# Full four-phase kernel in hand-synchronised Bass: ternary weight quantisation, split-precision projections, differential attention and a gated feed-forward with two layer norms

A Trainium2 kernel in raw Bass, reviewed for correctness before it was run.

## The reference

~~~python
import numpy as np
import jax
import jax.numpy as jnp
def _softmax(x, axis=-1):
    return jax.nn.softmax(x, axis=axis)
def _gelu(x):
    return jax.nn.gelu(x, approximate=True)
def _silu(x):
    return jax.nn.silu(x)
def _sigmoid(x):
    return jax.nn.sigmoid(x)
def _layernorm(x, axis=-1, eps=1e-05):
    m = jnp.mean(x, axis=axis, keepdims=True)
    v = jnp.var(x, axis=axis, keepdims=True)
    return (x - m) / jnp.sqrt(v + eps)
def _scatter_add(tgt, idx, src, axis=0):
    return tgt.at[idx].add(src)
def _segment_sum(src, seg, n):
    return jax.ops.segment_sum(src, seg, n)
kernel_name = 'mk_seq_postln_d1_jaxref_r4_eefe30'
def setup_inputs(seed: int=0):
    np.random.seed(seed)
    _w = jnp.asarray
    def _L0_attn_setup():
        import jax, jax.numpy as jnp
        import numpy as np
        D_MODEL = 512
        NUM_HEADS = 16
        HEAD_DIM = D_MODEL // NUM_HEADS
        LAYER_IDX = 0
        NUM_LAYERS = 13
        REINIT_LAMBDA = 0.8
        def _heads(t, B, S):
            return t.reshape(B, S, NUM_HEADS, HEAD_DIM).transpose(0, 2, 1, 3)
        key = jax.random.key(seed)
        ks = jax.random.split(key, 8)
        B, S = (2, 512)
        x = jax.random.normal(ks[0], (B, S, D_MODEL), dtype=jnp.float32)
        init = 1.0 / np.sqrt(D_MODEL)
        def w(k):
            return jax.random.uniform(k, (D_MODEL, D_MODEL), dtype=jnp.float32, minval=-init, maxval=init)
        lam_init = REINIT_LAMBDA * ((LAYER_IDX + 1) / NUM_LAYERS)
        return {'x': x, 'q1_w': w(ks[1]), 'k1_w': w(ks[2]), 'q2_w': w(ks[3]), 'k2_w': w(ks[4]), 'v_w': w(ks[5]), 'o_w': w(ks[6]), 'lambda_param': jnp.full((NUM_HEADS,), lam_init, dtype=jnp.float32)}
    _L0_attn_in = _L0_attn_setup()
    def _L0_ffn_setup():
        import jax, jax.numpy as jnp
        import numpy as np
        D_MODEL = 512
        HIDDEN = int(2 * D_MODEL * 4 / 3)
        def ternary_quant(w):
            s = jnp.mean(jnp.abs(w))
            q = jnp.clip(jnp.round(w / s), -1.0, 1.0) * s
            return w + jax.lax.stop_gradient(q - w)
        key = jax.random.key(seed)
        k0, k1, k2, k3 = jax.random.split(key, 4)
        x = jax.random.normal(k0, (4, 1024, D_MODEL), dtype=jnp.float32)
        std_in = 1.0 / np.sqrt(D_MODEL)
        std_h = 1.0 / np.sqrt(HIDDEN)
        w1 = jax.random.uniform(k1, (HIDDEN, D_MODEL), jnp.float32, -std_in, std_in)
        w3 = jax.random.uniform(k2, (HIDDEN, D_MODEL), jnp.float32, -std_in, std_in)
        w2 = jax.random.uniform(k3, (D_MODEL, HIDDEN), jnp.float32, -std_h, std_h)
        return {'x': x, 'w1': w1, 'w3': w3, 'w2': w2}
    _L0_ffn_in = _L0_ffn_setup()
    _d = {'L0_attn_x': _L0_attn_in['x'], 'L0_attn_q1_w': _L0_attn_in['q1_w'], 'L0_attn_k1_w': _L0_attn_in['k1_w'], 'L0_attn_q2_w': _L0_attn_in['q2_w'], 'L0_attn_k2_w': _L0_attn_in['k2_w'], 'L0_attn_v_w': _L0_attn_in['v_w'], 'L0_attn_o_w': _L0_attn_in['o_w'], 'L0_attn_lambda_param': _L0_attn_in['lambda_param'], 'L0_ffn_w1': _L0_ffn_in['w1'], 'L0_ffn_w3': _L0_ffn_in['w3'], 'L0_ffn_w2': _L0_ffn_in['w2']}
    _x0 = _d['L0_attn_x']
    _d['L0_attn_x'] = jax.random.normal(jax.random.fold_in(jax.random.key(seed), 1), (2, 1024, 512), dtype=_x0.dtype)
    del _x0
    return _d
def reference(L0_attn_x, L0_attn_q1_w, L0_attn_k1_w, L0_attn_q2_w, L0_attn_k2_w, L0_attn_v_w, L0_attn_o_w, L0_attn_lambda_param, L0_ffn_w1, L0_ffn_w3, L0_ffn_w2):
    def _L0_attn_ref(x, q1_w, k1_w, q2_w, k2_w, v_w, o_w, lambda_param):
        import jax, jax.numpy as jnp
        import numpy as np
        D_MODEL = 512
        NUM_HEADS = 16
        HEAD_DIM = D_MODEL // NUM_HEADS
        LAYER_IDX = 0
        NUM_LAYERS = 13
        REINIT_LAMBDA = 0.8
        def _heads(t, B, S):
            return t.reshape(B, S, NUM_HEADS, HEAD_DIM).transpose(0, 2, 1, 3)
        B, S, _ = x.shape
        q1 = _heads(x @ q1_w.T, B, S)
        k1 = _heads(x @ k1_w.T, B, S)
        q2 = _heads(x @ q2_w.T, B, S)
        k2 = _heads(x @ k2_w.T, B, S)
        v = _heads(x @ v_w.T, B, S)
        scale = jnp.sqrt(jnp.float32(HEAD_DIM))
        attn1 = jax.nn.softmax(jnp.einsum('bhqd,bhkd->bhqk', q1, k1) / scale, axis=-1)
        attn2 = jax.nn.softmax(jnp.einsum('bhqd,bhkd->bhqk', q2, k2) / scale, axis=-1)
        lam = lambda_param.reshape(1, NUM_HEADS, 1, 1)
        out = jnp.einsum('bhqk,bhkd->bhqd', attn1 - lam * attn2, v)
        out = out.transpose(0, 2, 1, 3).reshape(B, S, D_MODEL)
        return out @ o_w.T
    def _L0_ffn_ref(x, w1, w3, w2):
        import jax, jax.numpy as jnp
        import numpy as np
        D_MODEL = 512
        HIDDEN = int(2 * D_MODEL * 4 / 3)
        def ternary_quant(w):
            s = jnp.mean(jnp.abs(w))
            q = jnp.clip(jnp.round(w / s), -1.0, 1.0) * s
            return w + jax.lax.stop_gradient(q - w)
        w1q = ternary_quant(w1)
        w3q = ternary_quant(w3)
        w2q = ternary_quant(w2)
        h1 = jnp.einsum('bsd,hd->bsh', x, w1q)
        h3 = jnp.einsum('bsd,hd->bsh', x, w3q)
        g = jax.nn.silu(h1) * h3
        return jnp.einsum('bsh,dh->bsd', g, w2q)
    x = L0_attn_x
    x = _layernorm(x + _L0_attn_ref(x, L0_attn_q1_w, L0_attn_k1_w, L0_attn_q2_w, L0_attn_k2_w, L0_attn_v_w, L0_attn_o_w, L0_attn_lambda_param), axis=-1)
    x = _layernorm(x + _L0_ffn_ref(x, L0_ffn_w1, L0_ffn_w3, L0_ffn_w2), axis=-1)
    return x
_drawn_inputs = setup_inputs
def setup_inputs(seed=0):
    import zlib
    import numpy as np
    out = dict(_drawn_inputs(seed))
    spreads = {'L0_attn_lambda_param': (0.0615384615957737, 0.6)}
    factors = {'L0_attn_q1_w': 8.0,
     'L0_attn_k1_w': 7.967,
     'L0_attn_q2_w': 8.0,
     'L0_attn_k2_w': 8.0,
     'L0_attn_v_w': 4.791,
     'L0_attn_o_w': 4.723}
    for name, (base, spread) in spreads.items():
        noise = np.random.default_rng([zlib.crc32(name.encode()), seed]).standard_normal(out[name].shape)
        drawn = base * np.exp(spread * noise) if base else spread * noise
        out[name] = jnp.asarray(drawn.astype(out[name].dtype))
    for name, factor in factors.items():
        out[name] = (out[name] * factor).astype(out[name].dtype)
    return out
~~~

## The kernel

A first version; none has passed the check yet.

The kernel computes one post-norm layer in four blocks: ternarise the feed-forward weights, project q/k/v, run the two-softmax attention, then do output projection, norm, gated FFN and norm. Projections and scores run on float32r operands split into high and low parts, the scores as one 96-row contraction of stacked (hi, hi, lo) against (hi, lo, hi). The FFN runs on fp16 high/low activation parts against exact -1/0/1 weights. Both softmaxes share one value product, through `mix = e0 - lam*Z1/Z2*e1` with division by `Z1` after it. Explicit semaphores software-pipeline 16 units per group, over 16 groups.

~~~python
from contextlib import ExitStack
import concourse.bass as bass
from concourse import mybir
F32 = mybir.dt.float32
F32R = mybir.dt.float32r
F16 = mybir.dt.float16
ALU = mybir.AluOpType
ACT = mybir.ActivationFunctionType
AX = mybir.AxisListType
P = 128
B, S, D = 2, 1024, 512
H, DH = 16, 32
HIDDEN = int(2 * D * 4 / 3)
T = B * S
KC = D // P
FC = -(-HIDDEN // P)
HP = FC * P
LAST = HIDDEN - (FC - 1) * P
G = P // DH
NG = H // G
QB = 512
NQB = S // QB
SC = S // P
HALF = 256
HT = HALF // P
NH2 = QB // HALF
UNITS = NH2 * G * HT
NGRP = B * NQB * NG
MATS = 4
EPS = 1e-5
SCORE_SCALE = float(DH) ** -0.5
XSCALE = 1024.0
GSCALE = 2.0 ** -24
def ternary_weights(nc, ctx, w1T, w3T, w2T, w13, w2, facs):
    sb, sem = scopes(nc, ctx)
    raw = sb("q_raw", [P, 3, FC * D], F32)
    tmp = sb("q_tmp", [P, HP * KC], F16)
    part = sb("q_part", [P, 3], F32)
    total = sb("q_total", [P, 3], F32)
    half = sb("q_half", [P, 6], F32)
    prod = sb("q_prod", [P, 1], F32)
    zeroed, loaded, summed, reduced, step, done = (sem(n) for n in ("q_zeroed", "q_loaded", "q_summed",
                                                                   "q_reduced", "q_step", "q_done"))
    r1, r3 = (raw[:, m, 0:KC * HIDDEN].rearrange("p (c f) -> p c f", c=KC) for m in (0, 1))
    r2 = raw[:, 2, :].rearrange("p (c d) -> p c d", c=FC)
    with nc.Block() as block:
        @block.sync
        def _(sp):
            sp.dma_start(r1, w1T.rearrange("(c p) f -> p c f", p=P)).then_inc(loaded, 16)
            sp.dma_start(r3, w3T.rearrange("(c p) f -> p c f", p=P)).then_inc(loaded, 16)
            sp.wait_ge(zeroed, 1)
            sp.dma_start(r2[:, 0:FC - 1, :], w2T[0:(FC - 1) * P, :].rearrange("(c p) d -> p c d", p=P)).then_inc(loaded, 16)
            sp.dma_start(r2[0:LAST, FC - 1, :], w2T[(FC - 1) * P:HIDDEN, :]).then_inc(loaded, 16)
        @block.gpsimd
        def _(pool):
            nc.gpsimd.memset(r2[:, FC - 1, :], 0.0).then_inc(zeroed, 1)
            pool.wait_ge(summed, 3)
            nc.gpsimd.partition_all_reduce(total[:], part[:], P, bass.bass_isa.ReduceOp.add).then_inc(reduced, 1)
        @block.vector
        def _(dve):
            dve.wait_ge(loaded, 64)
            for m, r in enumerate((r1, r3, r2)):
                nc.vector.tensor_reduce(part[:, m:m + 1], r, axis=AX.XY, op=ALU.add,
                                        apply_absolute_value=True).then_inc(summed, 1)
            dve.wait_ge(reduced, 1)
            inv = 1.0 / (HIDDEN * D)
            nc.vector.tensor_scalar(half[:, 0:3], total[:], inv * 0.5, None, ALU.mult).then_inc(step, 1)
            nc.vector.tensor_scalar(half[:, 3:6], total[:], inv * -0.5, None, ALU.mult).then_inc(step, 1)
            dve.wait_ge(step, 2)
            nc.vector.tensor_scalar(facs[:, 0:1], half[:, 0:1], 1.0 / XSCALE, None, ALU.mult).then_inc(step, 1)
            nc.vector.tensor_tensor(prod[:], half[:, 0:1], half[:, 1:2], ALU.mult).then_inc(step, 1)
            dve.wait_ge(step, 4)
            nc.vector.tensor_scalar(facs[:, 1:2], prod[:], half[:, 2:3], 4.0 / (XSCALE * XSCALE * GSCALE),
                                    ALU.mult, ALU.mult).then_inc(done, 1)
            t = tmp[:, 0:KC * HIDDEN].rearrange("p (c f) -> p c f", c=KC)
            t2 = tmp[:, 0:FC * D].rearrange("p (c d) -> p c d", c=FC)
            n = 4
            for m in (0, 1):
                nc.vector.memset(w13[:, m, :, HIDDEN:HP], 0.0).then_inc(done, 1)
            for m, r, below, out in ((0, r1, t, w13[:, 0, :, 0:HIDDEN]), (1, r3, t, w13[:, 1, :, 0:HIDDEN]),
                                     (2, r2, t2, w2[:])):
                nc.vector.tensor_scalar(below, r, half[:, 3 + m:4 + m], None, ALU.is_lt).then_inc(step, 1)
                n += 1
                dve.wait_ge(step, n)
                nc.vector.scalar_tensor_tensor(out, r, half[:, m:m + 1], below, ALU.is_gt,
                                               ALU.subtract).then_inc(step, 1)
                n += 1
                dve.wait_ge(step, n)
def scopes(nc, ctx):
    def sb(name, shape, dt):
        return ctx.enter_context(nc.sbuf_tensor(name, shape, dt))
    def sem(name):
        return ctx.enter_context(nc.semaphore(name))
    return sb, sem
def projections(nc, ctx, xT, wT, qk, vs, psum):
    sb, sem = scopes(nc, ctx)
    NW = 5
    w_raw = sb("p_w_raw", [P, 2, KC * D], F32)
    w_hi = sb("p_w_hi", [P, NW, KC, D], F32R)
    w_lo = sb("p_w_lo", [P, NW, KC, D], F32R)
    x_raw = sb("p_x_raw", [P, KC, S], F32)
    x_hi = sb("p_x_hi", [P, KC, S], F32R)
    x_lo = sb("p_x_lo", [P, KC, S], F32R)
    out_hi = sb("p_out_hi", [P, 2, D], F32R)
    out_lo = sb("p_out_lo", [P, 2, D], F32R)
    out_v = sb("p_out_v", [P, 2, D], F32)
    w_in = [sem(f"p_w_in{i}") for i in range(2)]
    x_in, w_split_hi, w_split_lo, x_split_hi, x_split_lo, product, got_hi, got_lo = (sem(n) for n in (
        "p_x_in", "p_w_split_hi", "p_w_split_lo", "p_x_split_hi", "p_x_split_lo", "p_product", "p_got_hi", "p_got_lo"))
    stored = [sem(f"p_stored{i}") for i in range(2)]
    NB = 4
    jobs = [("qk", m, mt, tb) for tb in range(S // D) for m in range(MATS) for mt in range(KC)]
    jobs += [("v", 0, 0, tt) for tt in range(SC)]
    NJ = len(jobs)
    with nc.Block() as block:
        @block.sync
        def _(sp):
            for w in range(NW):
                if w >= 2:
                    sp.wait_ge(w_split_lo, w - 1)
                sp.dma_start(w_raw[:, w % 2, :].rearrange("p (c d) -> p c d", c=KC),
                             wT[w].rearrange("(c p) d -> p c d", p=P)).then_inc(w_in[w % 2], 16)
            with sp.Fori(0, B) as b:
                sp.wait_ge(x_split_lo, b * KC)
                sp.dma_start(x_raw[:], xT[bass.ds(b, 1)].rearrange("a (c p) t -> p (a c) t", p=P)).then_inc(x_in, 16)
                for j, (kind, m, mt, tb) in enumerate(jobs):
                    sp.wait_ge(got_lo, b * NJ + j + 1)
                    if kind == "qk":
                        for part, stage in ((0, out_hi), (1, out_lo)):
                            dst = qk[bass.ds(b, 1), m, part, mt * P:(mt + 1) * P, tb * D:(tb + 1) * D]
                            sp.dma_start(dst.rearrange("a f t -> f (a t)"),
                                         stage[:, j % 2, :].bitcast(F32)).then_inc(stored[j % 2], 16)
                    else:
                        for c in range(2):
                            dst = vs[bass.ds(b, 1), tb * P:(tb + 1) * P, c * HALF:(c + 1) * HALF]
                            sp.dma_start(dst.rearrange("a t f -> t (a f)"),
                                         out_v[:, j % 2, c * HALF:(c + 1) * HALF]).then_inc(stored[j % 2], 16)
            for i in range(2):
                sp.wait_ge(stored[i], B * NJ // 2 * 32)
        @block.scalar
        def _(act):
            for w in range(NW):
                act.wait_ge(w_in[w % 2], 16 * (w // 2 + 1))
                nc.scalar.activation(w_hi[:, w].rearrange("p c d -> p (c d)"), w_raw[:, w % 2, :],
                                     ACT.Copy).then_inc(w_split_hi, 1)
            with act.Fori(0, B) as b:
                act.wait_ge(x_in, b * 16 + 16)
                act.wait_ge(product, b * NJ)
                for c in range(KC):
                    nc.scalar.activation(x_hi[:, c, :], x_raw[:, c, :], ACT.Copy).then_inc(x_split_hi, 1)
                for j, (kind, m, mt, tb) in enumerate(jobs):
                    act.wait_ge(product, b * NJ + j + 1)
                    act.wait_ge(stored[j % 2], b * (NJ // 2 * 32) + j // 2 * 32)
                    if kind == "v":
                        nc.scalar.activation(out_v[:, j % 2, 0:HALF], psum[:, j % NB, 0:HALF], ACT.Copy).then_inc(got_hi, 1)
                    else:
                        nc.scalar.activation(out_hi[:, j % 2, :], psum[:, j % NB, :], ACT.Copy,
                                             scale=SCORE_SCALE if m % 2 == 0 else 1.0).then_inc(got_hi, 1)
        @block.vector
        def _(dve):
            for w in range(NW):
                dve.wait_ge(w_split_hi, w + 1)
                nc.vector.tensor_tensor(w_lo[:, w].rearrange("p c d -> p (c d)"), w_raw[:, w % 2, :],
                                        w_hi[:, w].rearrange("p c d -> p (c d)").bitcast(F32), ALU.subtract).then_inc(w_split_lo, 1)
            with dve.Fori(0, B) as b:
                dve.wait_ge(product, b * NJ)
                for c in range(KC):
                    dve.wait_ge(x_split_hi, b * KC + c + 1)
                    nc.vector.tensor_tensor(x_lo[:, c, :], x_raw[:, c, :], x_hi[:, c, :].bitcast(F32),
                                            ALU.subtract).then_inc(x_split_lo, 1)
                for j, (kind, m, mt, tb) in enumerate(jobs):
                    dve.wait_ge(got_hi, b * NJ + j + 1)
                    if kind == "v":
                        nc.vector.tensor_copy(out_v[:, j % 2, HALF:D], psum[:, j % NB, HALF:D]).then_inc(got_lo, 1)
                    else:
                        nc.vector.scalar_tensor_tensor(out_lo[:, j % 2, :], psum[:, j % NB, :],
                                                       SCORE_SCALE if m % 2 == 0 else 1.0,
                                                       out_hi[:, j % 2, :].bitcast(F32), ALU.mult, ALU.subtract).then_inc(got_lo, 1)
        @block.tensor
        def _(pe):
            pe.wait_ge(w_split_lo, NW)
            with pe.Fori(0, B) as b:
                for j, (kind, m, mt, tb) in enumerate(jobs):
                    if j == 0:
                        pe.wait_ge(x_split_lo, b * KC + KC)
                    if j >= NB:
                        pe.wait_ge(got_lo, b * NJ + j - NB + 1)
                    else:
                        pe.wait_ge(got_lo, b * NJ)
                    n = 0
                    for xp, wp in ((x_hi, w_hi), (x_hi, w_lo), (x_lo, w_hi)):
                        for c in range(KC):
                            if kind == "qk":
                                lhsT, rhs = wp[:, m, c, mt * P:(mt + 1) * P], xp[:, c, tb * D:(tb + 1) * D]
                            else:
                                lhsT, rhs = xp[:, c, tb * P:(tb + 1) * P], wp[:, MATS, c, :]
                            last = nc.tensor.matmul(psum[:, j % NB, :], lhsT, rhs, start=n == 0, stop=n == 3 * KC - 1)
                            n += 1
                    last.then_inc(product, 1)
def attention(nc, ctx, lam, qk, vs, oT, ident, psum):
    sb, sem = scopes(nc, ctx)
    k_st = sb("k_st", [3 * DH, G, 2, S], F32R)
    q_st = sb("q_st", [3 * DH, G, 2, QB], F32R)
    v_st = sb("v_st", [P, SC, P], F32)
    e = sb("e", [P, 2, 2, S], F32)
    mix = sb("mix", [P, 2, S], F32)
    mixT = sb("mixT", [P, NH2, SC, G, HALF], F32)
    nmax = sb("nmax", [P, 2, 2], F32)
    sums = sb("sums", [P, UNITS, 2], F32)
    rsum = sb("rsum", [P, UNITS, 2], F32)
    coef = sb("coef", [P, UNITS], F32)
    ratio = sb("ratio", [P, UNITS], F32)
    ones = sb("ones", [P, P], F32)
    nlam = sb("nlam", [P, NGRP * G], F32)
    nlam4 = sb("nlam4", [P, G], F32)
    lam_raw = sb("lam_raw", [P, H], F32)
    rep = sb("rep", [P, HT, G, DH], F32)
    rT = sb("rT", [P, HALF], F32)
    o_out = sb("o_out", [P, 2, HALF], F32)
    score_bank = [psum[:, 2 * a:2 * a + 2, :] for a in range(2)]
    flip_bank = [psum[:, 4 + i, :] for i in range(2)]
    pv_bank = psum[:, 6, 0:HALF]
    r_bank = psum[:, 7, 0:HALF]
    stack_in = [sem(f"a_stack_in{h}") for h in range(G)]
    scored = [sem(f"a_scored{a}") for a in range(2)]
    maxed = [sem(f"a_maxed{a}") for a in range(2)]
    exped = [sem(f"a_exped{a}") for a in range(2)]
    v_in, inverted, weighted, combined, flipped, evacuated, pv_done, rep_ready, rep_flipped, rT_ready, o_ready, lam_in, lam_step = (
        sem("a_" + n) for n in ("v_in", "inverted", "weighted", "combined", "flipped", "evacuated", "pv_done", "rep_ready",
                                "rep_flipped", "rT_ready", "o_ready", "lam_in", "lam_step"))
    stored = [sem(f"a_stored{i}") for i in range(2)]
    divided = sem("a_divided")
    def unit(u):
        half, rest = divmod(u, G * HT)
        return half, rest // HT, rest % HT
    def load_stacks(sp, i, h):
        b, tb, g = i // (NQB * NG), (i // NG) % NQB, i % NG
        for a in range(2):
            for slot, part in enumerate((0, 0, 1)):
                src = qk[bass.ds(b, 1), 2 * a, part, bass.ds(g * P + h * DH, DH), bass.ds(tb * QB, QB)]
                sp.dma_start(q_st[slot * DH:(slot + 1) * DH, h, a, :].bitcast(F32),
                             src.rearrange("a f t -> f (a t)")).then_inc(stack_in[h], 16)
            for slot, part in enumerate((0, 1, 0)):
                src = qk[bass.ds(b, 1), 2 * a + 1, part, bass.ds(g * P + h * DH, DH), :]
                sp.dma_start(k_st[slot * DH:(slot + 1) * DH, h, a, :].bitcast(F32),
                             src.rearrange("a f t -> f (a t)")).then_inc(stack_in[h], 16)
    def store_out(sp, i, half):
        sp.wait_ge(o_ready, 2 * i + half + 1)
        dst = oT[bass.ds((i % NG) * P, P), bass.ds((i // NG) * QB + half * HALF, HALF)]
        sp.dma_start(dst, o_out[:, half, :]).then_inc(stored[half], 16)
    def load_v(sp, i):
        sp.wait_ge(pv_done, 2 * i)
        b, g = i // (NQB * NG), i % NG
        sp.dma_start(v_st[:], vs[bass.ds(b, 1), :, bass.ds(g * P, P)].rearrange("a (c p) f -> p (a c) f", p=P)).then_inc(v_in, 16)
    with nc.Block() as block:
        @block.sync
        def _(sp):
            sp.dma_start(lam_raw[:], lam.partition_broadcast(P)).then_inc(lam_in, 16)
            for h in range(G):
                load_stacks(sp, 0, h)
            with sp.Fori(0, NGRP - 1) as i:
                load_v(sp, i)
                for h in range(G):
                    sp.wait_ge(scored[1], UNITS * i + UNITS // 2 + HT * (h + 1))
                    load_stacks(sp, i + 1, h)
                    if h == 1:
                        store_out(sp, i, 0)
                store_out(sp, i, 1)
            load_v(sp, NGRP - 1)
            store_out(sp, NGRP - 1, 0)
            store_out(sp, NGRP - 1, 1)
            for half in range(2):
                sp.wait_ge(stored[half], 16 * NGRP)
        @block.gpsimd
        def _(pool):
            pool.wait_ge(lam_in, 16)
            for r in range(NGRP * G // H):
                nc.gpsimd.tensor_scalar(nlam[:, r * H:(r + 1) * H], lam_raw[:], -1.0, 1.0, ALU.mult, ALU.mult).then_inc(lam_step, 1)
            nc.gpsimd.memset(ones[:], 1.0).then_inc(lam_step, 1)
            base = NGRP * G // H + 1
            pool.wait_ge(lam_step, base)
            with pool.Fori(0, NGRP) as i:
                pool.wait_ge(weighted, UNITS * i)
                nc.gpsimd.tensor_tensor(nlam4[:], nlam[:, bass.ds(i * G, G)], ones[:, 0:G], ALU.mult).then_inc(lam_step, 1)
                pool.wait_ge(lam_step, i + base + 1)
                for u in range(UNITS):
                    half, h, qt = unit(u)
                    pool.wait_ge(inverted, UNITS * i + u + 1)
                    nc.gpsimd.tensor_tensor(ratio[:, u:u + 1], sums[:, u, 0:1], rsum[:, u, 1:2], ALU.mult).then_inc(divided, 1)
                    pool.wait_ge(divided, UNITS * i + u + 1)
                    nc.gpsimd.tensor_tensor(coef[:, u:u + 1], ratio[:, u:u + 1], nlam4[:, h:h + 1], ALU.mult).then_inc(weighted, 1)
                    if u % (UNITS // 2) == UNITS // 2 - 1:
                        pool.wait_ge(rep_flipped, 2 * i + half)
                        src = rsum[:, half * G * HT:(half + 1) * G * HT, 0].rearrange("p (h q) -> p h q", h=G)
                        for q in range(HT):
                            last = nc.gpsimd.tensor_tensor(rep[:, q], src[:, :, q].unsqueeze(2).to_broadcast([P, G, DH]),
                                                           ones[:].rearrange("p (h d) -> p h d", d=DH), ALU.mult)
                        last.then_inc(rep_ready, 1)
        def act_unit(act, i, u, first):
            half, h, qt = unit(u)
            n = UNITS * i + u
            for a in range(2):
                act.wait_ge(maxed[a], n + 1)
                if not (first and u < 2):
                    act.wait_ge(combined, n - 1)
                nc.scalar.activation(e[:, a, u % 2, :], score_bank[a].rearrange("p b k -> p (b k)"), ACT.Exp,
                                     bias=nmax[:, a, u % 2:u % 2 + 1],
                                     accum_out=sums[:, u, a:a + 1]).then_inc(exped[a], 1)
        def act_evacuate(act, i, u, first):
            if first and u < 2:
                return
            m = (u - 2) % UNITS
            half, h, qt = unit(m)
            n = UNITS * i + u - 2
            if m % (UNITS // 2) == 0 and not first:
                act.wait_ge(pv_done, 2 * i + half - 1)
            for t in range(2):
                act.wait_ge(flipped, 2 * n + t + 1)
                nc.scalar.activation(mixT[:, half, t * 4:t * 4 + 4, h, qt * P:(qt + 1) * P],
                                     flip_bank[t].rearrange("p (c q) -> p c q", q=P), ACT.Copy).then_inc(evacuated, 1)
        def act_half(act, hn):
            act.wait_ge(rep_flipped, hn + 1)
            act.wait_ge(o_ready, hn)
            nc.scalar.activation(rT[:], r_bank, ACT.Copy).then_inc(rT_ready, 1)
        @block.scalar
        def _(act):
            def step(i, first):
                for u in range(UNITS):
                    act_unit(act, i, u, first)
                    act_evacuate(act, i, u, first)
                    if u == 3 and not first:
                        act_half(act, 2 * i - 1)
                    if u == 3 + UNITS // 2:
                        act_half(act, 2 * i)
            step(0, True)
            with act.Fori(1, NGRP) as i:
                step(i, False)
            for u in range(2):
                act_evacuate(act, NGRP, u, False)
            act_half(act, 2 * NGRP - 1)
        def combine(dve, i, u, first):
            if first and u == 0:
                return
            m = (u - 1) % UNITS
            n = UNITS * i + u - 1
            dve.wait_ge(weighted, n + 1)
            if not (first and u < 3):
                dve.wait_ge(flipped, 2 * (n - 1))
            nc.vector.scalar_tensor_tensor(mix[:, m % 2, :], e[:, 1, m % 2, :], coef[:, m:m + 1], e[:, 0, m % 2, :],
                                           ALU.mult, ALU.add).then_inc(combined, 1)
        def invert(dve, i, u, first):
            if first and u == 0:
                return
            m = (u - 1) % UNITS
            for a in range(2):
                dve.wait_ge(exped[a], UNITS * i + u)
            nc.vector.reciprocal(rsum[:, m, :], sums[:, m, :]).then_inc(inverted, 1)
        @block.vector
        def _(dve):
            def out(hn, half, stores):
                dve.wait_ge(pv_done, hn + 1)
                dve.wait_ge(rT_ready, hn + 1)
                dve.wait_ge(stored[half], stores)
                nc.vector.tensor_tensor(o_out[:, half, :], pv_bank, rT[:], ALU.mult).then_inc(o_ready, 1)
            def step(i, first):
                for u in range(UNITS):
                    n = UNITS * i + u
                    for a in range(2):
                        dve.wait_ge(scored[a], n + 1)
                        nc.vector.tensor_reduce(nmax[:, a, u % 2:u % 2 + 1], score_bank[a], axis=AX.XY, op=ALU.max,
                                                negate=True).then_inc(maxed[a], 1)
                        if a == 0:
                            invert(dve, i, u, first)
                    combine(dve, i, u, first)
                    if u == 3 and not first:
                        out(2 * i - 1, 1, 16 * (i - 1))
                    if u == 3 + UNITS // 2:
                        out(2 * i, 0, 16 * i)
            step(0, True)
            with dve.Fori(1, NGRP) as i:
                step(i, False)
            invert(dve, NGRP, 0, False)
            combine(dve, NGRP, 0, False)
            out(2 * NGRP - 1, 1, 16 * (NGRP - 1))
        def flip(pe, i, u, first):
            if first and u < 2:
                return
            m = (u - 2) % UNITS
            n = UNITS * i + u - 2
            pe.wait_ge(combined, n + 1)
            for c in range(SC):
                t = c // 4
                if c % 4 == 0 and not (first and u == 2):
                    pe.wait_ge(evacuated, 2 * (n - 1) + t + 1)
                last = nc.tensor.transpose(flip_bank[t][:, (c % 4) * P:(c % 4 + 1) * P],
                                           mix[:, m % 2, c * P:(c + 1) * P], ident[:])
                if c % 4 == 3:
                    last.then_inc(flipped, 1)
        def values(pe, i, half, nfirst):
            hn = 2 * i + half
            pe.wait_ge(evacuated, UNITS * (hn + 1))
            pe.wait_ge(v_in, 16 * i + 16)
            if not nfirst:
                pe.wait_ge(o_ready, hn)
            for c in range(SC):
                for h in range(G):
                    last = nc.tensor.matmul(pv_bank[h * DH:(h + 1) * DH, :], v_st[:, c, h * DH:(h + 1) * DH],
                                            mixT[:, half, c, h, :], start=c == 0, stop=c == SC - 1)
            last.then_inc(pv_done, 1)
            pe.wait_ge(rep_ready, hn + 1)
            if not nfirst:
                pe.wait_ge(rT_ready, hn)
            for q in range(HT):
                last = nc.tensor.transpose(r_bank[:, q * P:(q + 1) * P], rep[:, q].rearrange("p h d -> p (h d)"), ident[:])
            last.then_inc(rep_flipped, 1)
        @block.tensor
        def _(pe):
            def step(i, first):
                for u in range(UNITS):
                    half, h, qt = unit(u)
                    n = UNITS * i + u
                    if half == 0 and qt == 0:
                        pe.wait_ge(stack_in[h], 16 * 12 * i + 16 * 12)
                    for a in range(2):
                        if not (first and u == 0):
                            pe.wait_ge(exped[a], n)
                        for kb in range(S // 512):
                            last = nc.tensor.matmul(score_bank[a][:, kb, :],
                                                    q_st[:, h, a, half * HALF + qt * P:half * HALF + (qt + 1) * P],
                                                    k_st[:, h, a, kb * 512:(kb + 1) * 512], start=True, stop=True)
                        last.then_inc(scored[a], 1)
                    flip(pe, i, u, first)
                    if u == 2 and not first:
                        values(pe, i - 1, 1, False)
                    if u == 2 + UNITS // 2:
                        values(pe, i, 0, first)
            step(0, True)
            with pe.Fori(1, NGRP) as i:
                step(i, False)
            for u in range(2):
                flip(pe, NGRP, u, False)
            values(pe, NGRP - 1, 1, False)
def feed_forward(nc, ctx, x, oT, woT, w13, w2, facs, ident, out, psum):
    sb, sem = scopes(nc, ctx)
    TT = QB // P
    NBLK = T // QB
    wo_raw = sb("f_wo_raw", [P, KC, D], F32)
    wo_hi = sb("f_wo_hi", [P, KC, D], F32R)
    wo_lo = sb("f_wo_lo", [P, KC, D], F32R)
    o_raw = sb("f_o_raw", [P, KC, QB], F32)
    o_hi = sb("f_o_hi", [P, KC, QB], F32R)
    o_lo = sb("f_o_lo", [P, KC, QB], F32R)
    res = sb("f_res", [P, TT, D], F32)
    y = sb("f_y", [P, TT, D], F32)
    z = sb("f_z", [P, TT, D], F32)
    stats = sb("f_stats", [P, TT, 6], F32)
    pause = sb("f_pause", [P, 1], F32)
    mv = sb("f_mv", [P, 2, TT, 2], F32)
    rstd = sb("f_rstd", [P, 2, TT], F32)
    consts = sb("f_consts", [P, 1], F32)
    y_hi = sb("f_y_hi", [P, KC, QB], F16)
    y_lo = sb("f_y_lo", [P, KC, QB], F16)
    th = sb("f_th", [P, 2, QB], F32)
    gated = sb("f_gated", [P, 2, QB], F32)
    g_hi = sb("f_g_hi", [P, FC, QB], F16)
    g_lo = sb("f_g_lo", [P, FC, QB], F16)
    (w_in, x_in, w_hi_ok, w_lo_ok, o_hi_ok, o_lo_ok, projected, stat, powed, normed, dve_step, flipped, y_hi_ok, y_lo_ok,
     hidden, tanhed, gate_ok, g_hi_ok, g_lo_ok, down, stored, const_ok, hidden_used) = (sem("f_" + n) for n in (
         "w_in", "x_in", "w_hi_ok", "w_lo_ok", "o_hi_ok", "o_lo_ok", "projected", "stat", "powed", "normed", "dve_step",
         "flipped", "y_hi_ok", "y_lo_ok", "hidden", "tanhed", "gate_ok", "g_hi_ok", "g_lo_ok", "down", "stored", "const_ok", "hidden_used"))
    with nc.Block() as block:
        @block.sync
        def _(sp):
            sp.dma_start(wo_raw[:], woT.rearrange("(c p) d -> p c d", p=P)).then_inc(w_in, 16)
            with sp.Fori(0, NBLK) as k:
                sp.wait_ge(stat, 2 * TT * k)
                sp.dma_start(o_raw[:], oT[:, bass.ds(k * QB, QB)].rearrange("(c p) t -> p c t", p=P)).then_inc(x_in, 16)
                sp.dma_start(res[:], x[bass.ds(k * QB, QB), :].rearrange("(c p) d -> p c d", p=P)).then_inc(x_in, 16)
                for tt in range(TT):
                    sp.wait_ge(normed, 2 * TT * k + TT + tt + 1)
                    sp.dma_start(out[bass.ds(k * QB + tt * P, P), :], z[:, tt, :]).then_inc(stored, 16)
            sp.wait_ge(stored, 16 * TT * NBLK)
        @block.gpsimd
        def _(pool):
            nc.gpsimd.memset(consts[:], -0.5).then_inc(const_ok, 1)
            pool.wait_ge(const_ok, 1)
            with pool.Fori(0, NBLK) as k:
                for ln in range(2):
                    for tt in range(TT):
                        pool.wait_ge(stat, 2 * TT * k + TT * ln + tt + 1)
                        nc.gpsimd.tensor_tensor(rstd[:, ln, tt:tt + 1], mv[:, ln, tt, 1:2], consts[:], ALU.pow).then_inc(powed, 1)
                    if ln == 0:
                        for f in range(FC):
                            pool.wait_ge(g_hi_ok, FC * k + f + 1)
                            nc.gpsimd.tensor_tensor(g_lo[:, f, :], gated[:, f % 2, :], g_hi[:, f, :], ALU.subtract).then_inc(g_lo_ok, 1)
        def gate_copy(act, k, f):
            act.wait_ge(gate_ok, FC * k + f + 1)
            act.wait_ge(down, TT * k)
            nc.scalar.activation(g_hi[:, f, :], gated[:, f % 2, :], ACT.Copy).then_inc(g_hi_ok, 1)
        @block.scalar
        def _(act):
            act.wait_ge(w_in, 16)
            nc.scalar.activation(wo_hi[:].rearrange("p c d -> p (c d)"), wo_raw[:].rearrange("p c d -> p (c d)"), ACT.Copy).then_inc(w_hi_ok, 1)
            with act.Fori(0, NBLK) as k:
                act.wait_ge(x_in, 32 * k + 32)
                act.wait_ge(projected, TT * k)
                nc.scalar.activation(o_hi[:].rearrange("p c d -> p (c d)"), o_raw[:].rearrange("p c d -> p (c d)"), ACT.Copy).then_inc(o_hi_ok, 1)
                for c in range(KC):
                    act.wait_ge(flipped, KC * k + c + 1)
                    act.wait_ge(hidden, 2 * FC * k)
                    nc.scalar.activation(y_hi[:, c, :], psum[:, c % 2, :], ACT.Copy, scale=XSCALE).then_inc(y_hi_ok, 1)
                for f in range(FC):
                    act.wait_ge(hidden, 2 * FC * k + 2 * f + 1)
                    act.wait_ge(gate_ok, FC * k + f - 1) if f >= 2 else act.wait_ge(gate_ok, FC * k)
                    nc.scalar.activation(th[:, f % 2, :], psum[:, 2 + 2 * (f % 2), :], ACT.Tanh, scale=facs[:, 0:1]).then_inc(tanhed, 1)
                    if f >= 1:
                        gate_copy(act, k, f - 1)
                gate_copy(act, k, FC - 1)
        @block.vector
        def _(dve):
            dve.wait_ge(w_hi_ok, 1)
            nc.vector.tensor_tensor(wo_lo[:], wo_raw[:], wo_hi[:].bitcast(F32), ALU.subtract).then_inc(w_lo_ok, 1)
            def moments(ln, tt, base, count):
                dve.wait_ge(dve_step, base + 1)
                nc.vector.bn_stats(stats[:, tt, :], z[:, tt, :]).then_inc(dve_step, 1)
                dve.wait_ge(dve_step, base + 2)
                nc.vector.memset(pause[:], 0.0)
                nc.vector.bn_aggr(mv[:, ln, tt, :], stats[:, tt, :]).then_inc(dve_step, 1)
                dve.wait_ge(dve_step, base + 3)
                nc.vector.tensor_scalar(mv[:, ln, tt, 1:2], mv[:, ln, tt, 1:2], EPS, None, ALU.add).then_inc(stat, 1)
            def normalise(ln, tt, dst, count):
                dve.wait_ge(powed, count)
                nc.vector.tensor_scalar(dst, z[:, tt, :], mv[:, ln, tt, 0:1], rstd[:, ln, tt:tt + 1], ALU.subtract,
                                        ALU.mult).then_inc(normed, 1)
            with dve.Fori(0, NBLK) as k:
                dve.wait_ge(o_hi_ok, k + 1)
                dve.wait_ge(projected, TT * k)
                nc.vector.tensor_tensor(o_lo[:], o_raw[:], o_hi[:].bitcast(F32), ALU.subtract).then_inc(o_lo_ok, 1)
                for tt in range(TT):
                    dve.wait_ge(projected, TT * k + tt + 1)
                    dve.wait_ge(stored, 16 * TT * k)
                    nc.vector.tensor_tensor(z[:, tt, :], psum[:, 6 + tt % 2, :], res[:, tt, :], ALU.add).then_inc(dve_step, 1)
                    moments(0, tt, 6 * TT * k + 3 * tt, 0)
                    if tt:
                        normalise(0, tt - 1, y[:, tt - 1, :], 2 * TT * k + tt)
                normalise(0, TT - 1, y[:, TT - 1, :], 2 * TT * k + TT)
                for c in range(KC):
                    dve.wait_ge(y_hi_ok, KC * k + c + 1)
                    nc.vector.scalar_tensor_tensor(y_lo[:, c, :], psum[:, c % 2, :], XSCALE, y_hi[:, c, :], ALU.mult,
                                                   ALU.subtract).then_inc(y_lo_ok, 1)
                for f in range(FC):
                    dve.wait_ge(tanhed, FC * k + f + 1)
                    if f >= 2:
                        dve.wait_ge(g_lo_ok, FC * k + f - 1)
                    else:
                        dve.wait_ge(g_lo_ok, FC * k)
                    nc.vector.scalar_tensor_tensor(gated[:, f % 2, :], th[:, f % 2, :], 1.0, psum[:, 2 + 2 * (f % 2), :],
                                                   ALU.add, ALU.mult).then_inc(hidden_used, 1)
                    dve.wait_ge(hidden, 2 * FC * k + 2 * f + 2)
                    dve.wait_ge(hidden_used, FC * k + f + 1)
                    nc.vector.scalar_tensor_tensor(gated[:, f % 2, :], gated[:, f % 2, :], GSCALE, psum[:, 3 + 2 * (f % 2), :],
                                                   ALU.mult, ALU.mult).then_inc(gate_ok, 1)
                for tt in range(TT):
                    dve.wait_ge(down, TT * k + tt + 1)
                    nc.vector.scalar_tensor_tensor(z[:, tt, :], psum[:, 6 + tt % 2, :], facs[:, 1:2], y[:, tt, :], ALU.mult,
                                                   ALU.add).then_inc(dve_step, 1)
                    moments(1, tt, 6 * TT * k + 3 * (TT + tt), 0)
                    if tt:
                        normalise(1, tt - 1, z[:, tt - 1, :], 2 * TT * k + TT + tt)
                normalise(1, TT - 1, z[:, TT - 1, :], 2 * TT * k + 2 * TT)
        @block.tensor
        def _(pe):
            pe.wait_ge(w_lo_ok, 1)
            with pe.Fori(0, NBLK) as k:
                pe.wait_ge(o_lo_ok, k + 1)
                for tt in range(TT):
                    if tt >= 2:
                        pe.wait_ge(dve_step, 6 * TT * k + 3 * (tt - 2) + 1)
                    else:
                        pe.wait_ge(dve_step, 6 * TT * k)
                    n = 0
                    for op, wp in ((o_hi, wo_hi), (o_hi, wo_lo), (o_lo, wo_hi)):
                        for c in range(KC):
                            last = nc.tensor.matmul(psum[:, 6 + tt % 2, :], op[:, c, tt * P:(tt + 1) * P], wp[:, c, :],
                                                    start=n == 0, stop=n == 3 * KC - 1)
                            n += 1
                    last.then_inc(projected, 1)
                pe.wait_ge(normed, 2 * TT * k + TT)
                for c in range(KC):
                    pe.wait_ge(y_lo_ok, KC * k + c - 1) if c >= 2 else pe.wait_ge(y_lo_ok, KC * k)
                    for tt in range(TT):
                        last = nc.tensor.transpose(psum[:, c % 2, tt * P:(tt + 1) * P], y[:, tt, c * P:(c + 1) * P], ident[:])
                    last.then_inc(flipped, 1)
                pe.wait_ge(y_lo_ok, KC * k + KC)
                for f in range(FC):
                    pe.wait_ge(gate_ok, FC * k + f - 1) if f >= 2 else pe.wait_ge(gate_ok, FC * k)
                    for m in range(2):
                        n = 0
                        for part in (y_hi, y_lo):
                            for c in range(KC):
                                last = nc.tensor.matmul(psum[:, 2 + m + 2 * (f % 2), :], w13[:, m, c, f * P:(f + 1) * P],
                                                        part[:, c, :], start=n == 0, stop=n == 2 * KC - 1)
                                n += 1
                        last.then_inc(hidden, 1)
                pe.wait_ge(g_lo_ok, FC * k + FC)
                for tt in range(TT):
                    if tt >= 2:
                        pe.wait_ge(dve_step, 6 * TT * k + 3 * (TT + tt - 2) + 1)
                    n = 0
                    for part in (g_hi, g_lo):
                        for f in range(FC):
                            last = nc.tensor.matmul(psum[:, 6 + tt % 2, :], part[:, f, tt * P:(tt + 1) * P], w2[:, f, :],
                                                    start=n == 0, stop=n == 2 * FC - 1)
                            n += 1
                    last.then_inc(down, 1)
def build(nc, x, xT, wT, woT, lam, w1T, w3T, w2T, out):
    qk = nc.dram_tensor("qk_parts", [B, MATS, 2, D, S], F32, kind="Internal").ap()
    vs = nc.dram_tensor("v_rows", [B, S, D], F32, kind="Internal").ap()
    oT = nc.dram_tensor("o_T", [D, T], F32, kind="Internal").ap()
    with ExitStack() as whole:
        sb, sem = scopes(nc, whole)
        psum = whole.enter_context(nc.psum_tensor("psum", [P, 8, 512], F32))
        w13 = sb("w13", [P, 2, KC, HP], F16)
        w2 = sb("w2", [P, FC, D], F16)
        facs = sb("facs", [P, 2], F32)
        ident = sb("ident", [P, P], F32)
        id_ok = sem("id_ok")
        with nc.Block() as block:
            @block.gpsimd
            def _(pool):
                nc.gpsimd.memset(ident[:], 0.0).then_inc(id_ok, 1)
                pool.wait_ge(id_ok, 1)
                nc.gpsimd.affine_select(out=ident[:], in_=ident[:], compare_op=ALU.not_equal, fill=1.0, base=0,
                                        pattern=[[-1, P]], channel_multiplier=1).then_inc(id_ok, 1)
        with ExitStack() as ctx:
            ternary_weights(nc, ctx, w1T, w3T, w2T, w13, w2, facs)
        with ExitStack() as ctx:
            projections(nc, ctx, xT, wT, qk, vs, psum)
        with ExitStack() as ctx:
            attention(nc, ctx, lam, qk, vs, oT, ident, psum)
        with ExitStack() as ctx:
            feed_forward(nc, ctx, x, oT, woT, w13, w2, facs, ident, out, psum)
def kernel(**inputs):
    import numpy as np
    import concourse.bacc as bacc
    from concourse.bass_utils import run_bass_kernel_spmd as run
    a = {k.replace("L0_", ""): np.asarray(v) for k, v in inputs.items()}
    laid = {
        "x": a["attn_x"].reshape(T, D),
        "xT": a["attn_x"].transpose(0, 2, 1),
        "wT": np.stack([a[f"attn_{n}_w"].T for n in ("q1", "k1", "q2", "k2", "v")]),
        "woT": a["attn_o_w"].T,
        "lam": a["attn_lambda_param"],
        "w1T": a["ffn_w1"].T,
        "w3T": a["ffn_w3"].T,
        "w2T": a["ffn_w2"].T,
    }
    laid = {k: np.ascontiguousarray(v) for k, v in laid.items()}
    nc = bacc.Bacc("TRN2", target_bir_lowering=False, num_devices=1)
    args = [nc.dram_tensor(f"in_{k}", v.shape, mybir.dt.from_np(v.dtype), kind="ExternalInput").ap() for k, v in laid.items()]
    out = nc.dram_tensor("out", (T, D), F32, kind="ExternalOutput").ap()
    build(nc, *args, out)
    r = run(nc, [{f"in_{k}": v for k, v in laid.items()}], core_ids=[0])
    return r.results[0]["out"].reshape(B, S, D)
~~~

## The check

The check is the build for the chip, then a run in the instruction-level simulator with its race detector on. The run must end, and the outputs must be finite and agree with the reference within bounds. The ways it can end:

A. it passes
B. a data race: two accesses to the same memory (SBUF, PSUM or DRAM) that nothing orders, a PSUM bank conflict among them
C. a semaphore race: a wait that different increments can meet, or an increment or clear that is not ordered with a wait and can change what the wait sees
D. deadlock or hang: instructions wait on each other for ever, whether the build finds the cycle, the simulator stops, or the run times out
E. NaN or inf turns up in an output or on the way
F. wrong values: finite, but they differ from the reference by more than the check allows
G. a read of memory that was never written or still holds another tile's data, or an access out of bounds
H. the build refuses the kernel: no space, an operand or instruction that the hardware rules do not allow, or a check of the builder such as low-precision accumulation
I. the chip stops the program with an error

## The review, before the run

Counts used: `UNITS`=16, `NGRP`=16, `NJ`=40, `FC`=11, `TT`=4, `NBLK`=4. Let n be the global unit number.

**Attention**
- Score banks 0-3: PE waits `exped[a] >= n`, DVE reduces, then ACT reads after `maxed[a] >= n+1`. No two engines share a bank unordered.
- `e`: ACT waits `combined >= n-1`, which frees slot n-2. `nmax` is covered by the PE's `exped` wait.
- `mix`: combining unit k waits `flipped >= 2*(k-1)`, so unit k-2 has left the slot.
- Flip banks 4-5: `evacuated >= 2*(n-1)+t+1` names the same bank of the previous unit.
- `mixT`: at m=0 ACT needs `pv_done >= 2i-1`; at m=8 it needs 2i. Each is the previous group's use of that half. `values` waits for 16 evacuations per half, which is 8 units × 2.
- `pv_bank`: four accumulation groups are open at once in one bank, at output partitions 0/32/64/96. The Trainium skill's PSUM page says `first_mm` clears only the written 32-partition quadrants, so `start=c == 0` per head is sound. These operands are F32, not F32R.
- `rT`, `r_bank`, `rep`, `o_out`: waits on `o_ready >= hn`, `rT_ready >= hn`, `rep_flipped >= hn` and `stored[half]` close each reuse.
- `rsum`: DVE rewrites unit 0 one group later. Pool's `rep` read precedes its later `weighted` increments, which DVE has already waited for.
- Stacks: 12 DMAs per head per group, waited as 192*(i+1). The reload waits `scored[1] >= 16i+8+2(h+1)`, exactly that head's last unit.

**Deadlock**
- PE `values(i-1, 1)` at u=2 needs ACT's evacuation at u=1 and Pool's `rep` for unit 15, which DVE inverts at u=0.
- DVE `out` at u=3 follows it. SP then passes `store_out(i-1, 1)` and issues `load_v(i)` before PE needs it at u=10.
- The epilogue reaches 256 units, 32 value halves and 256 per `stored`. No cycle found.

**Projections**
- `psum[:, j % 4]` is freed by `got_lo`, which implies `got_hi`. `stored[j % 2]` gains 32 per job, and ACT waits for every job issued so far on that parity.
- `x_hi` and `x_lo` wait `product >= b*NJ`. SBUF is about 194,056 B per partition including the persistent tiles, which fits.

**Feed-forward**
- `dve_step` gains 24 per block; the waits at 3*(tt-2)+1 and 3*(TT+tt-2)+1 are the bank-freeing adds.
- `gated`, `th` and `g_hi`/`g_lo` are two deep or guarded by `down`. DVE's read of `res` is ordered through ACT's `x_in` wait and `o_hi_ok`.
- `z` waits `stored >= 64k`. The in-place `gated` and `mv` updates have completion waits.

**Initialisation and numerics**
- The hidden columns past 1365 in `w13` are zeroed. The last `w2` chunk is zeroed before its 85-row DMA.
- Scaling: `facs[:, 1]` = s1·s2·s3/(2·XSCALE²·GSCALE), which matches the doubled silu. Normalised values times 1024 stay below about 23,200, inside fp16. The typical gate is tens and the extremes about a thousand.
- `Z1` and `Z2` are at least 1 after max subtraction. Ternary threshold flips from summation order should be rare and small.

**Doubtful places**
- Least trusted: `sp.dma_start(q_st[...].bitcast(F32), ...)` fills F32R matmul operands as F32. The stored values were already rounded to F32R, and an uncast load suits the sync queue. A builder that insists on an F32R producer would refuse it.
- The column tile at partition 96, `rearrange("a f t -> f (a t)")` over a size-1 dynamic dim, Pool `ALU.pow` and `partition_all_reduce` also depend on builder support. The DMA filling F32R operands is the riskiest of these.
- Phase reuse of SBUF relies on a full barrier at the end of each `nc.Block()`; `done` and the last `id_ok` increment are never waited on.

Chances: A 53%, B 8%, C 4%, D 4%, E 1%, F 8%, G 2%, H 18%, I 2%.

Forecast: A.

## The result

The version passed the check.

## Why

The check passed, so the build accepted every instruction, the race detector found nothing unordered, and the values stayed within bounds. No earlier try and no run with a part left out is shown. The reasons below come from the code, and every slip named is not run.

**Attention rings.** `e` has two slots. ACT waits `act.wait_ge(combined, n - 1)` before it writes unit n, so units 0 to n-2 have been combined and the slot is free. With a wait one lower, the order against unit n-2's combine would rest on DVE's program order alone, through the `maxed` wait. `mix` is guarded the same way by `dve.wait_ge(flipped, 2 * (n - 1))`, because each unit raises `flipped` twice.

**`mixT` halves.** `pe.wait_ge(evacuated, UNITS * (hn + 1))` is exact because a half holds 8 units with 2 evacuations each, which is 16. ACT returns to a half only after `act.wait_ge(pv_done, 2 * i + half - 1)`, which names that half's matmuls in the previous group. With a count one lower, the order would rest on PE's program order, since the transposes behind ACT's `flipped` wait are issued after those matmuls.

**Small per-unit tiles.** `sums` and `coef` are rewritten 16 units later. ACT's `combined` wait implies that Pool has read the old `sums`. Pool's `inverted` wait follows ACT's exponential, which followed the old combine, so the old `coef` has been read. `nlam4` is rewritten after `pool.wait_ge(weighted, UNITS * i)`.

**DMA counters.** Each wait names everything issued on that semaphore so far. `stack_in[h]` gains 12 × 16 = 192 per group, and the reload waits for the head's last unit through `scored[1]`. In the projections, `stored[j % 2]` gains 32 per job and ACT waits for every earlier job of that parity. A threshold below the total in flight could be met by a mixture of transfers.

**DRAM between phases.** The projection block ends with a wait of `B * NJ // 2 * 32` = 1280 per parity. That equals 20 jobs × 2 trips × 32. The attention block waits for 16 × 16 = 256 on each `stored[half]`, which together cover `oT`.

**Value bank.** Four accumulation groups are open at once in `pv_bank`, each on its own 32 partitions. By the page cited in the review, the first matmul clears written bits only on the quadrants it writes, so `start=c == 0` for one head leaves the others alone. Two groups open in one quadrant of a bank cannot both use the start flag, by the same page, because the second start clears the first group's bits.

**Same-engine dependences.** The in-place `gated` update waits on `hidden_used`, and the in-place `mv` update waits on `dve_step`. `dve_step` gains 3 per tile, 24 per block, and the PE waits match that.

**Numbers.** Slots (0, 0, 1) against (0, 1, 0) give hi·hi + hi·lo + lo·hi. Using the same order on both sides would give hi·hi twice and lose the cross terms. `facs[:, 1:2]` works out to s1·s2·s3 / (2·XSCALE²·GSCALE), which undoes the scaling of `gated`.

The result does not tell how much margin the values had, how many ternary entries differ from the reference, or how many bits an F32R operand keeps.

## On a chip

The pass leaves open the precision of F32R matmuls and of the activation functions on silicon: the Trainium skill's ScalarE page measures `Exp` off by up to 165 ULP, and nothing shown says how closely the simulator follows either. No chip run is shown, so speed and the behaviour of the hand-placed `pause` memset between `bn_stats` and `bn_aggr` are open too.

## The review in hindsight

The forecast was right. What supported it was replacing several symbolic waits by counts: 192 per head in `stack_in`, 16 evacuations per half, 24 `dve_step` increments per block, and 256 units at the end. The deadlock pass also followed the real chain, from `values(i-1, 1)` through `out` and `store_out` to `load_v`.

The largest doubt, 18% on a refusal by the build, rested on no printed rule. The F32R loads through `bitcast(F32)`, the column tile at partition 96, the dynamic `rearrange`, Pool `ALU.pow` and `partition_all_reduce` were listed as depending on builder support, and all were accepted.

One gap stands out. The review did not close the reuse of `sums`, `coef` and `nlam4` across groups, although each is rewritten every group and read by another engine or by a later Pool instruction. The orderings exist, through `combined`, `inverted` and `weighted`, but the review reached its answer without stating them.

## What to carry to other kernels

In a hand-synchronised pipeline, write each wait as a number and name the last reader it covers, for the first trip, a steady trip and the epilogue. Include the one-column statistics as well as the large tiles.

For a DMA semaphore, check that the threshold equals everything issued on it so far; the Trainium skill's DMA page explains that an intermediate value does not tell which bytes have landed. When several accumulation groups are open at once in a PSUM bank, check that each has its own 32-partition quadrant before accepting a start flag per group.
